# Redistribution of the selective-scan steps around the next group's attention phase, with the matching DMA and decay loop bounds

A Trainium2 kernel in raw Bass, reviewed for correctness before it was run.

## The reference

~~~python
import numpy as np
import jax
import jax.numpy as jnp
def _softmax(x, axis=-1):
    return jax.nn.softmax(x, axis=axis)
def _gelu(x):
    return jax.nn.gelu(x, approximate=True)
def _silu(x):
    return jax.nn.silu(x)
def _sigmoid(x):
    return jax.nn.sigmoid(x)
def _layernorm(x, axis=-1, eps=1e-05):
    m = jnp.mean(x, axis=axis, keepdims=True)
    v = jnp.var(x, axis=axis, keepdims=True)
    return (x - m) / jnp.sqrt(v + eps)
def _scatter_add(tgt, idx, src, axis=0):
    return tgt.at[idx].add(src)
def _segment_sum(src, seg, n):
    return jax.ops.segment_sum(src, seg, n)
kernel_name = 'mk_perceiver_d1_seqx_r2_0f4abe'
def setup_inputs(seed: int=0):
    np.random.seed(seed)
    _w = jnp.asarray
    def _rec_inputs():
        import jax
        import jax.numpy as jnp
        _rk = jax.random.key(seed)
        x = 7.22e-05 + 1 * jax.random.normal(jax.random.fold_in(_rk, 1), (16, 64, 512), jnp.float32)
        _lenS = 64 - jax.random.randint(jax.random.fold_in(_rk, 7), (16,), 0, max(1, 64 // 4) + 1, jnp.int32)
        _lenS2 = 512 - jax.random.randint(jax.random.fold_in(_rk, 8), (16,), 0, max(1, 512 // 4) + 1, jnp.int32)
        _ctx_1024P = jax.random.normal(jax.random.fold_in(_rk, 11), (16, 16, 512), jnp.float32)
        _ctx_1024c = jax.random.dirichlet(jax.random.fold_in(_rk, 511), 0.3 * jnp.ones((16,), jnp.float32), (16, 512))
        _ctx_1024t = jnp.einsum('bsk,bkd->bsd', _ctx_1024c, _ctx_1024P)
        _ctx_1024t = _ctx_1024t * jax.lax.rsqrt(jnp.mean(jnp.square(_ctx_1024t)) + 1e-12) * 0.953939
        ctx_1024 = 4.13588e-05 + 0.999923 * (_ctx_1024t + 0.3 * jax.random.normal(jax.random.fold_in(_rk, 611), (16, 512, 512), jnp.float32))
        return (x, ctx_1024)
    x, ctx_1024 = _rec_inputs()
    def _L0_xattn_setup():
        import jax, jax.numpy as jnp
        import numpy as np
        H = 16
        DK = 64
        D_MODEL = 512
        key = jax.random.key(seed)
        ks = jax.random.split(key, 9)
        B, T, D = (4, 1024, D_MODEL)
        scale = 1.0 / np.sqrt(D)
        return {'Q': jax.random.normal(ks[0], (B, T, D), dtype=jnp.float32), 'K': jax.random.normal(ks[1], (B, T, D), dtype=jnp.float32), 'V': jax.random.normal(ks[2], (B, T, D), dtype=jnp.float32), 'Wq': jax.random.normal(ks[3], (D, D), dtype=jnp.float32) * scale, 'bq': jax.random.normal(ks[4], (D,), dtype=jnp.float32) * scale, 'Wk': jax.random.normal(ks[5], (D, D), dtype=jnp.float32) * scale, 'bk': jax.random.normal(ks[6], (D,), dtype=jnp.float32) * scale, 'Wv': jax.random.normal(ks[7], (D, D), dtype=jnp.float32) * scale, 'bv': jax.random.normal(ks[8], (D,), dtype=jnp.float32) * scale}
    _L0_xattn_all = _L0_xattn_setup()
    _L0_xattn_in = {k: v for k, v in _L0_xattn_all.items() if k in ('Wq', 'bq', 'Wk', 'bk', 'Wv', 'bv')}
    del _L0_xattn_all
    def _L0_attn_setup():
        import jax, jax.numpy as jnp
        import numpy as np
        D_MODEL = 512
        D_STATE = 16
        D_CONV = 4
        EXPAND = 2
        D_INNER = D_MODEL * EXPAND
        BATCH = 4
        SEQLEN = 2048
        def _selective_scan(xc, delta, A, B, C, D):
            batch, seqlen, d_inner = xc.shape
            d_state = A.shape[1]
            def step(h, inp):
                x_t, dt, B_t, C_t = inp
                A_disc = jnp.exp(dt[:, :, None] * A[None])
                h = A_disc * h + dt[:, :, None] * B_t[:, None, :] * x_t[:, :, None]
                y_t = jnp.einsum('bds,bs->bd', h, C_t) + D[None, :] * x_t
                return (h, y_t)
            h0 = jnp.zeros((batch, d_inner, d_state), xc.dtype)
            xs = (jnp.swapaxes(xc, 0, 1), jnp.swapaxes(delta, 0, 1), jnp.swapaxes(B, 0, 1), jnp.swapaxes(C, 0, 1))
            _, ys = jax.lax.scan(step, h0, xs)
            return jnp.swapaxes(ys, 0, 1)
        key = jax.random.key(seed)
        ks = jax.random.split(key, 10)
        s = 1.0 / np.sqrt(D_MODEL)
        si = 1.0 / np.sqrt(D_INNER)
        return {'x': jax.random.normal(ks[0], (BATCH, SEQLEN, D_MODEL), jnp.float32), 'x_proj_w': jax.random.normal(ks[1], (D_INNER, D_MODEL), jnp.float32) * s, 'dt_proj_w': jax.random.normal(ks[2], (D_INNER, D_MODEL), jnp.float32) * s, 'dt_proj_b': jax.random.normal(ks[3], (D_INNER,), jnp.float32) * 0.1, 'A_log': jax.random.normal(ks[4], (D_INNER, D_STATE), jnp.float32), 'D': jnp.ones((D_INNER,), jnp.float32), 'B_proj_w': jax.random.normal(ks[5], (D_STATE, D_MODEL), jnp.float32) * s, 'C_proj_w': jax.random.normal(ks[6], (D_STATE, D_MODEL), jnp.float32) * s, 'conv_w': jax.random.normal(ks[7], (D_INNER, 1, D_CONV), jnp.float32) * 0.5, 'conv_b': jax.random.normal(ks[8], (D_INNER,), jnp.float32) * 0.1, 'out_proj_w': jax.random.normal(ks[9], (D_MODEL, D_INNER), jnp.float32) * si}
    _L0_attn_all = _L0_attn_setup()
    _L0_attn_in = {k: v for k, v in _L0_attn_all.items() if k in ('x_proj_w', 'dt_proj_w', 'dt_proj_b', 'A_log', 'D', 'B_proj_w', 'C_proj_w', 'conv_w', 'conv_b', 'out_proj_w')}
    del _L0_attn_all
    def _L0_ffn_setup():
        import jax, jax.numpy as jnp
        import numpy as np
        TOP_K = 4
        N_GROUP = 4
        TOPK_GROUP = 2
        ROUTED_SCALING = 1.0
        def _route(x_flat, gate_weight, e_bias):
            T = x_flat.shape[0]
            E = gate_weight.shape[0]
            logits = jnp.einsum('th,eh->te', x_flat, gate_weight)
            scores = jax.nn.sigmoid(logits)
            scores_for_choice = scores + e_bias[None, :]
            grp = scores_for_choice.reshape(T, N_GROUP, E // N_GROUP)
            top2, _ = jax.lax.top_k(grp, 2)
            group_scores = top2.sum(axis=-1)
            _, group_idx = jax.lax.top_k(group_scores, TOPK_GROUP)
            group_mask = jax.nn.one_hot(group_idx, N_GROUP, dtype=scores.dtype).sum(axis=1)
            score_mask = jnp.repeat(group_mask, E // N_GROUP, axis=1)
            tmp_scores = jnp.where(score_mask > 0, scores_for_choice, 0.0)
            _, topk_idx = jax.lax.top_k(tmp_scores, TOP_K)
            topk_weight = jnp.take_along_axis(scores, topk_idx, axis=1)
            denom = topk_weight.sum(axis=-1, keepdims=True) + 1e-20
            topk_weight = topk_weight / denom * ROUTED_SCALING
            return (topk_idx, topk_weight)
        key = jax.random.key(seed)
        k1, k2, k3, k4, k5 = jax.random.split(key, 5)
        B, S, H, I, E = (1, 1024, 512, 256, 16)
        hidden_states = jax.random.normal(k1, (B, S, H), dtype=jnp.float32)
        gate_weight = jax.random.normal(k2, (E, H), dtype=jnp.float32) * (1.0 / np.sqrt(H))
        e_bias = jnp.zeros((E,), dtype=jnp.float32)
        gate_proj = jax.random.normal(k3, (E, I, H), dtype=jnp.float32) * 0.02
        up_proj = jax.random.normal(k4, (E, I, H), dtype=jnp.float32) * 0.02
        down_proj = jax.random.normal(k5, (E, H, I), dtype=jnp.float32) * 0.02
        return {'hidden_states': hidden_states, 'gate_weight': gate_weight, 'e_bias': e_bias, 'gate_proj': gate_proj, 'up_proj': up_proj, 'down_proj': down_proj}
    _L0_ffn_all = _L0_ffn_setup()
    _L0_ffn_in = {k: v for k, v in _L0_ffn_all.items() if k in ('gate_weight', 'e_bias', 'gate_proj', 'up_proj', 'down_proj')}
    del _L0_ffn_all
    return {'x': x, 'ctx_1024': ctx_1024, 'L0_xattn_Wq': _L0_xattn_in['Wq'], 'L0_xattn_bq': _L0_xattn_in['bq'], 'L0_xattn_Wk': _L0_xattn_in['Wk'], 'L0_xattn_bk': _L0_xattn_in['bk'], 'L0_xattn_Wv': _L0_xattn_in['Wv'], 'L0_xattn_bv': _L0_xattn_in['bv'], 'L0_attn_x_proj_w': _L0_attn_in['x_proj_w'], 'L0_attn_dt_proj_w': _L0_attn_in['dt_proj_w'], 'L0_attn_dt_proj_b': _L0_attn_in['dt_proj_b'], 'L0_attn_A_log': _L0_attn_in['A_log'], 'L0_attn_D': _L0_attn_in['D'], 'L0_attn_B_proj_w': _L0_attn_in['B_proj_w'], 'L0_attn_C_proj_w': _L0_attn_in['C_proj_w'], 'L0_attn_conv_w': _L0_attn_in['conv_w'], 'L0_attn_conv_b': _L0_attn_in['conv_b'], 'L0_attn_out_proj_w': _L0_attn_in['out_proj_w'], 'L0_ffn_gate_weight': _L0_ffn_in['gate_weight'], 'L0_ffn_e_bias': _L0_ffn_in['e_bias'], 'L0_ffn_gate_proj': _L0_ffn_in['gate_proj'], 'L0_ffn_up_proj': _L0_ffn_in['up_proj'], 'L0_ffn_down_proj': _L0_ffn_in['down_proj']}
def reference(x, ctx_1024, L0_xattn_Wq, L0_xattn_bq, L0_xattn_Wk, L0_xattn_bk, L0_xattn_Wv, L0_xattn_bv, L0_attn_x_proj_w, L0_attn_dt_proj_w, L0_attn_dt_proj_b, L0_attn_A_log, L0_attn_D, L0_attn_B_proj_w, L0_attn_C_proj_w, L0_attn_conv_w, L0_attn_conv_b, L0_attn_out_proj_w, L0_ffn_gate_weight, L0_ffn_e_bias, L0_ffn_gate_proj, L0_ffn_up_proj, L0_ffn_down_proj):
    import jax
    import jax.numpy as jnp
    def _L0_xattn_ref(Q, K, V, Wq, bq, Wk, bk, Wv, bv):
        import jax, jax.numpy as jnp
        import numpy as np
        H = 16
        DK = 64
        D_MODEL = 512
        B = Q.shape[0]
        def proj(x, W, b):
            y = jnp.einsum('btd,ed->bte', x, W) + b
            return y.reshape(B, -1, H, DK).transpose(0, 2, 1, 3)
        q = proj(Q, Wq, bq)
        k = proj(K, Wk, bk)
        v = proj(V, Wv, bv)
        scores = jnp.einsum('bhqd,bhkd->bhqk', q, k) / jnp.sqrt(jnp.float32(DK))
        attn = jax.nn.softmax(scores, axis=-1)
        out = jnp.einsum('bhqk,bhkd->bhqd', attn, v)
        return out.transpose(0, 2, 1, 3).reshape(B, -1, D_MODEL)
    def _L0_attn_ref(x, x_proj_w, dt_proj_w, dt_proj_b, A_log, D, B_proj_w, C_proj_w, conv_w, conv_b, out_proj_w):
        import jax, jax.numpy as jnp
        import numpy as np
        D_MODEL = 512
        D_STATE = 16
        D_CONV = 4
        EXPAND = 2
        D_INNER = D_MODEL * EXPAND
        BATCH = 4
        SEQLEN = 2048
        def _selective_scan(xc, delta, A, B, C, D):
            batch, seqlen, d_inner = xc.shape
            d_state = A.shape[1]
            def step(h, inp):
                x_t, dt, B_t, C_t = inp
                A_disc = jnp.exp(dt[:, :, None] * A[None])
                h = A_disc * h + dt[:, :, None] * B_t[:, None, :] * x_t[:, :, None]
                y_t = jnp.einsum('bds,bs->bd', h, C_t) + D[None, :] * x_t
                return (h, y_t)
            h0 = jnp.zeros((batch, d_inner, d_state), xc.dtype)
            xs = (jnp.swapaxes(xc, 0, 1), jnp.swapaxes(delta, 0, 1), jnp.swapaxes(B, 0, 1), jnp.swapaxes(C, 0, 1))
            _, ys = jax.lax.scan(step, h0, xs)
            return jnp.swapaxes(ys, 0, 1)
        seqlen = x.shape[1]
        x_inner = x @ x_proj_w.T
        xc = jax.lax.conv_general_dilated(jnp.swapaxes(x_inner, 1, 2), conv_w, window_strides=(1,), padding=[(D_CONV - 1, 0)], dimension_numbers=('NCH', 'OIH', 'NCH'), feature_group_count=D_INNER)
        xc = jnp.swapaxes(xc + conv_b[None, :, None], 1, 2)
        xc = jax.nn.silu(xc)
        B = x @ B_proj_w.T
        C = x @ C_proj_w.T
        delta = jax.nn.softplus(x @ dt_proj_w.T + dt_proj_b)
        A = -jnp.exp(A_log.astype(jnp.float32))
        y = _selective_scan(xc, delta, A, B, C, D)
        return y @ out_proj_w.T
    def _L0_ffn_ref(hidden_states, gate_weight, e_bias, gate_proj, up_proj, down_proj):
        import jax, jax.numpy as jnp
        import numpy as np
        TOP_K = 4
        N_GROUP = 4
        TOPK_GROUP = 2
        ROUTED_SCALING = 1.0
        def _route(x_flat, gate_weight, e_bias):
            T = x_flat.shape[0]
            E = gate_weight.shape[0]
            logits = jnp.einsum('th,eh->te', x_flat, gate_weight)
            scores = jax.nn.sigmoid(logits)
            scores_for_choice = scores + e_bias[None, :]
            grp = scores_for_choice.reshape(T, N_GROUP, E // N_GROUP)
            top2, _ = jax.lax.top_k(grp, 2)
            group_scores = top2.sum(axis=-1)
            _, group_idx = jax.lax.top_k(group_scores, TOPK_GROUP)
            group_mask = jax.nn.one_hot(group_idx, N_GROUP, dtype=scores.dtype).sum(axis=1)
            score_mask = jnp.repeat(group_mask, E // N_GROUP, axis=1)
            tmp_scores = jnp.where(score_mask > 0, scores_for_choice, 0.0)
            _, topk_idx = jax.lax.top_k(tmp_scores, TOP_K)
            topk_weight = jnp.take_along_axis(scores, topk_idx, axis=1)
            denom = topk_weight.sum(axis=-1, keepdims=True) + 1e-20
            topk_weight = topk_weight / denom * ROUTED_SCALING
            return (topk_idx, topk_weight)
        B, S, H = hidden_states.shape
        E = gate_proj.shape[0]
        x = hidden_states.reshape(-1, H).astype(jnp.float32)
        topk_idx, topk_weight = _route(x, gate_weight, e_bias)
        combine = (jax.nn.one_hot(topk_idx, E, dtype=x.dtype) * topk_weight[..., None]).sum(axis=1)
        g = jnp.einsum('th,eih->tei', x, gate_proj)
        u = jnp.einsum('th,eih->tei', x, up_proj)
        act = jax.nn.silu(g) * u
        expert_out = jnp.einsum('tei,ehi->teh', act, down_proj)
        y = jnp.einsum('teh,te->th', expert_out, combine)
        return y.reshape(B, S, H)
    x = x + _L0_xattn_ref(_layernorm(x, axis=-1), ctx_1024, ctx_1024, L0_xattn_Wq, L0_xattn_bq, L0_xattn_Wk, L0_xattn_bk, L0_xattn_Wv, L0_xattn_bv)
    x = x + _L0_attn_ref(_layernorm(x, axis=-1), L0_attn_x_proj_w, L0_attn_dt_proj_w, L0_attn_dt_proj_b, L0_attn_A_log, L0_attn_D, L0_attn_B_proj_w, L0_attn_C_proj_w, L0_attn_conv_w, L0_attn_conv_b, L0_attn_out_proj_w)
    x = x + _L0_ffn_ref(_layernorm(x, axis=-1), L0_ffn_gate_weight, L0_ffn_e_bias, L0_ffn_gate_proj, L0_ffn_up_proj, L0_ffn_down_proj)
    return x
_drawn_inputs = setup_inputs
def setup_inputs(seed=0):
    import zlib
    import numpy as np
    out = dict(_drawn_inputs(seed))
    spreads = {'L0_attn_D': (1.0, 0.2), 'L0_ffn_e_bias': (0.0, 0.8)}
    factors = {'L0_xattn_bq': 3.773,
     'L0_xattn_bk': 8.0,
     'L0_ffn_gate_weight': 8.0,
     'L0_ffn_gate_proj': 8.0,
     'L0_ffn_up_proj': 8.0,
     'L0_ffn_down_proj': 8.0}
    for name, (base, spread) in spreads.items():
        noise = np.random.default_rng([zlib.crc32(name.encode()), seed]).standard_normal(out[name].shape)
        drawn = base * np.exp(spread * noise) if base else spread * noise
        out[name] = jnp.asarray(drawn.astype(out[name].dtype))
    for name, factor in factors.items():
        out[name] = (out[name] * factor).astype(out[name].dtype)
    return out
~~~

## The kernel before

This version passed the check below.

Parts that the change does not touch are left out, as marked.

~~~python
from contextlib import ExitStack
import concourse.bass as bass
from concourse import mybir
ALU = mybir.AluOpType
ACT = mybir.ActivationFunctionType
F32 = mybir.dt.float32
F32R = mybir.dt.float32r
AX_X = mybir.AxisListType.X
P = 128
D = 512
DC = D // P
T = 64
NB = 16
S_CTX = 512
KEYS = S_CTX // 2
KC = KEYS // P
G = 4
GB = NB // G
GT = GB * T
NT = GT // P
NU = 2 * GB
TI = T // 2
H = 8
DH = D // H
Q = H * TI
QB = Q // P
DI = 1024
NBK = DI // P
NS = 16
SW = NBK * GT
TAPS = 4
E = 16
TOPK = 4
I = 256
IC = I // P
NG = 4
PIECES = 2
RAW = 5
CA = G - 1
JA = E * CA
JOBS = JA + E
SCAN_FROM = 4
SCAN_JOBS = 39
OUT_JOB = SCAN_FROM + SCAN_JOBS + 1
BK_PER_NORM = 512 // (NT * P)
EPS = 1e-5
RESET = 1e30
C_BQ = 0
C_BV = C_BQ + DC
C_DTB = C_BV + DC
C_CW = C_DTB + NBK
C_CB = C_CW + NBK * TAPS
C_D = C_CB + NBK
C_A = C_D + NBK
C_BK = C_A + NBK * NS
C_EB = C_BK + DC * H
C_T4 = C_EB + E
C_T16 = C_T4 + NG * NG
C_ID = C_T16 + E * E
C_END = C_ID + P
# ... lines 61 to 77 left out
SCAN_PARTS = 4
STATS_UNIT = 3
def scan_parts(j):
    return [(q // SCAN_PARTS, q % SCAN_PARTS) for q in range(SCAN_PARTS, NS * SCAN_PARTS)
            if SCAN_FROM + (q - SCAN_PARTS) * SCAN_JOBS // ((NS - 1) * SCAN_PARTS) == j]
def perceiver_block(nc, x, ctx_t, ctx_n, wq_t, wk, wv_t, xp_t, dt_t, bc_t, ow_t, gate_t,
                    eg_t, eu_t, ed_t, params, bc_dram, out):
    with ExitStack() as es:
        def sb(name, cols, dtype=F32, stack=es):
            return stack.enter_context(nc.sbuf_tensor(name, [P, cols], dtype))
        def sem(name):
            return es.enter_context(nc.semaphore(name))
# ... lines 90 to 93 left out
        sb8 = nrm_[0:H, 0:NU * Q].rearrange("p (u h i) -> p u h i", u=NU, h=H)
        bcT = nrm_[0:2 * NS, 0:GT]
        comb_ = sb("comb", G * NT * E)
        xT_ = sb("normed_t", DC * GT)
# ... lines 98 to 124 left out
        with ExitStack() as early:
            ctx_ = sb("ctx", 2 * (DC * KEYS + KC * D), stack=early)
            ctxT = [ctx_[:, s * 2048:s * 2048 + 1024].rearrange("p (c k) -> p c k", c=DC) for s in range(2)]
            ctxN = [ctx_[:, s * 2048 + 1024:s * 2048 + 2048].rearrange("p (j d) -> p j d", j=KC) for s in range(2)]
            w_ = sb("attn_weights", 3 * DC * D, stack=early)
            wq, wkt, wv = (w_[:, k * 2048:(k + 1) * 2048].rearrange("p (c d) -> p c d", c=DC) for k in range(3))
            pp_ = sb("probs", 4 * QB * KEYS, stack=early)
            prob = [pp_[:, s * 512:(s + 1) * 512].rearrange("p (b k) -> p b k", b=QB) for s in range(2)]
            probT = [pp_[:, 1024 + s * 512:1536 + s * 512].rearrange("p (j q) -> p j q", j=KC) for s in range(2)]
            qT_ = sb("q_t", DC * GT, stack=early)
            qT = qT_[:, :].rearrange("p (m t) -> p m t", m=DC)
            del_0 = sb("delta_even", SW, stack=early)
            u_0 = sb("u_even", SW, stack=early)
            XP = GB * (T + TAPS - 1)
            xi_ = sb("conv_in", 2 * 2 * XP, stack=early)
            xi = [xi_[:, s * 2 * XP:(s + 1) * 2 * XP].rearrange("p (k t) -> p k t", t=T + TAPS - 1) for s in range(2)]
            bcw_ = sb("bc_weights", DC * 2 * NS, stack=early)
            bcw = bcw_[:, :].rearrange("p (c n) -> p c n", c=DC)
            QT_ = sb("queries_ctx", NU * DC * Q, stack=early)
            QT = QT_[:, :].rearrange("p (u c q) -> p u c q", u=NU, c=DC)
            dtw = QT_[:, 0:4096].rearrange("p (c n) -> p c n", c=DC)
            xp = QT_[:, 4096:8192].rearrange("p (c n) -> p c n", c=DC)
            sp_tmp = QT_[:, 0:SW]
            th_tmp = QT_[:, SW:2 * SW]
        del_s = [del_0[:, :], del_1[:, :]]
        u_s = [u_0[:, :], u_1[:, :]]
        dlt, u = ([a.rearrange("p (k t) -> p k t", k=NBK) for a in v] for v in (del_s, u_s))
        raw = [sb(f"raw_w{q}", 1024)[:, :] for q in range(3)]
        def gate_up_slot(s):
            return [[sb(f"w_{n}{p}_{s}", 1024, F32R)[:, :].rearrange("p (c i) -> p c i", c=DC) for p in range(PIECES)]
                    for n in ("hi", "lo")]
        def input_slot(s):
            return [sb(f"x_{n}_{s}", DC * GT, F32R)[:, :] for n in ("hi", "lo")]
        def down_slot(s):
            return sb(f"w_down_{s}", IC * D)[:, :].rearrange("p (i d) -> p i d", i=IC)
        w_gu = [gate_up_slot(0)]
        xm = [input_slot(0), input_slot(1)]
        hid = [sb(f"hidden_{s}", IC * GT)[:, :] for s in range(2)]
        w_dn = [down_slot(0)]
        w_gu.append(gate_up_slot(1))
        xm.append(input_slot(2))
        w_dn.append(down_slot(1))
        raw += [sb(f"raw_w{q}", 1024)[:, :] for q in range(3, RAW)]
        rank_ = sb("rank_scratch", 2 * NT * E * E)
        rk1, rk2 = (rank_[:, k * NT * E * E:(k + 1) * NT * E * E] for k in range(2))
        bank = [es.enter_context(nc.psum_tensor(f"bank{i}", [P, 512], F32)) for i in range(8)]
        X = [(bank[0], bank[1]), (bank[2], bank[3])]
        Y = [(bank[4], bank[5]), (bank[6], bank[7])]
        par_in = sem("params_in")
        x_in = sem("x_in")
        xr_in = sem("x_rest_in")
        sw_in = sem("small_w_in")
        wq_in = sem("wq_in")
        wk_in = sem("wk_in")
        wv_in = sem("wv_in")
        ctxT_in = [sem(f"ctx_t_in{s}") for s in range(2)]
        ctxN_in = [sem(f"ctx_n_in{s}") for s in range(2)]
        dtw_in = sem("dt_w_in")
        xpw_in = sem("xp_w_in")
        ow_in = sem("out_w_in")
        raw_in = [sem(f"raw_w_in{q}") for q in range(RAW)]
        down_in = [sem(f"down_w_in{s}") for s in range(2)]
        bc_in = [sem(f"bc_in{s}") for s in range(2)]
        bc_out = sem("bc_written")
        out_done = sem("out_done")
        act_step = sem("act_step")
        dve_step = sem("dve_step")
        aexp = sem("a_exp")
        ones_rdy = sem("constants_ready")
        pad_rdy = sem("conv_pads_ready")
        var_rdy = sem("var_ready")
        std_rdy = sem("std_ready")
        nrm_rdy = sem("norm_ready")
        a_full = sem("bankA_full")
        a_free = sem("bankA_free")
        d_full = sem("bankD_full")
        d_free = sem("bankD_free")
        sb8_rdy = sem("qbk_ready")
        q_full = sem("ctx_queries_full")
        q_free = sem("ctx_queries_copied")
        s_full = sem("scores_full")
        nm_rdy = sem("neg_max_ready")
        p_exp = sem("probs_exp")
        sum_rdy = sem("sum_inverted")
        p_nrm = sem("probs_normed")
        t_full = sem("probsT_full")
        t_copied = sem("probsT_copied")
        x1_rdy = sem("attn_added")
        bc_rdy = sem("bc_ready")
        conv_done = sem("conv_done")
        sp_rdy = sem("softplus_ready")
        tanh_rdy = sem("tanh_ready")
        dl_rdy = sem("delta_ready")
        ys_rdy = sem("y_started")
        da_rdy = sem("decay_ready")
        scan_rd = sem("decay_read")
        step_done = sem("scan_step_done")
        w_hi_rdy = sem("w_hi_ready")
        w_rdy = sem("w_split")
        xt_rdy = sem("experts_x_t_ready")
        xm_rdy = sem("experts_x_split")
        lg_rdy = sem("logits_ready")
        x_full = sem("x_pair_full")
        x_free = sem("x_pair_free")
        th_rdy = sem("tanh_gate_ready")
        h_rdy = sem("hidden_ready")
        y_full = sem("y_pair_full")
        y_free = sem("y_pair_free")
        out_rdy = sem("out_ready")
        SOFT = 2
        TAIL = 2
        LEAD = 4
        NORM_A = DC // BK_PER_NORM
        QPAIRS = DC * DC // 2
        ATTN_A = DC + 2 * NU + DC
        PROJ_A = 1 + NBK
        GROUP_A = 2 * NORM_A + ATTN_A + PROJ_A
        CONV_JOBS = [NORM_A + ATTN_A + NORM_A + 1 + NBK // 2 + g * GROUP_A for g in range(G)]
        class Count:
            n = 0
        def ctx_read(n):
            return NORM_A + n // NU * GROUP_A + DC + 2 * (n % NU + 1)
        block = es.enter_context(nc.Block())
        @block.sync
        def _(sp):
            def load_ctx_t(n):
                if n < G * NU:
                    if n >= 2:
                        sp.wait_ge(s_full, n - 1)
                    sp.dma_start(ctxT[n % 2], ctx_t[n // 2, n % 2].rearrange("(c p) k -> p c k", p=P))\
                      .then_inc(ctxT_in[n % 2], 16)
            def load_ctx_n(n):
                if n < G * NU:
                    if n >= 2:
                        sp.wait_ge(a_full, ctx_read(n - 2))
                    rows = ctx_n[n // 2].rearrange("(j p two) d -> two p j d", p=P, two=2)
                    sp.dma_start(ctxN[n % 2], rows[n % 2]).then_inc(ctxN_in[n % 2], 16)
            def load_proj(g):
                sp.wait_ge(x1_rdy, g + 1)
                sp.dma_start(dtw, dt_t.rearrange("(c p) n -> p c n", p=P)).then_inc(dtw_in, 16)
                sp.dma_start(xp, xp_t.rearrange("(c p) n -> p c n", p=P)).then_inc(xpw_in, 16)
            def store_bc(g):
                sp.wait_ge(bc_rdy, g + 1)
                sp.dma_start(bc_dram[g], bcT).then_inc(bc_out, 16)
                sp.wait_ge(bc_out, 16 * (g + 1))
            def load_bc(k):
                if k >= 2:
                    sp.wait_ge(step_done, k - 1)
                src = bc_dram[k // NS].rearrange("(w s) t -> s w t", w=2)[k % NS]
                sp.dma_start(bcs[k % 2], src.unsqueeze(0).to_broadcast([P, 2, GT])).then_inc(bc_in[k % 2], 16)
            def load_raw(q):
                if q < 2 * E * PIECES:
                    if q >= RAW:
                        sp.wait_ge(w_rdy, q - RAW + 1)
                    elif q == 0:
                        sp.wait_ge(x1_rdy, G)
                    elif q == 3:
                        sp.wait_ge(ys_rdy, G)
                    w = (eg_t, eu_t)[q % 2][q // 2 % E]
                    sp.dma_start(raw[q % RAW].rearrange("p (c i) -> p c i", c=DC),
                                 w.rearrange("(c p) i -> p c i", p=P)).then_inc(raw_in[q % RAW], 16)
            def load_down(k):
                if k < 2 * E:
                    if k == 1:
                        sp.wait_ge(ys_rdy, G)
                    elif k >= 2:
                        sp.wait_ge(y_full, y_item(last_job(k - 2)) + 1)
                    sp.dma_start(w_dn[k % 2], ed_t[k % E].rearrange("(c p) d -> p c d", p=P)).then_inc(down_in[k % 2], 16)
            def store_out(first, end, ready):
                sp.wait_ge(out_rdy, ready)
                sp.dma_start(out[first * P:end * P].rearrange("(n p) d -> p n d", p=P), xs[:, first:end, :])\
                  .then_inc(out_done, 16)
            sp.dma_start(par[:, :], params).then_inc(par_in, 16)
            x_v = x.rearrange("(n p) d -> p n d", p=P)
            sp.dma_start(xs[:, 0:NT, :], x_v[:, 0:NT, :]).then_inc(x_in, 16)
            sp.dma_start(wq, wq_t.rearrange("(c p) e -> p c e", p=P)).then_inc(wq_in, 16)
            sp.dma_start(wkt, wk.rearrange("(c p) e -> p c e", p=P)).then_inc(wk_in, 16)
            load_ctx_t(0)
            load_ctx_t(1)
            load_ctx_n(0)
            sp.dma_start(wv, wv_t.rearrange("(c p) e -> p c e", p=P)).then_inc(wv_in, 16)
            sp.dma_start(xs[:, NT:, :], x_v[:, NT:, :]).then_inc(xr_in, 16)
            sp.dma_start(bcw, bc_t.rearrange("(c p) e -> p c e", p=P)).then_inc(sw_in, 16)
            sp.dma_start(gwt, gate_t.rearrange("(c p) e -> p c e", p=P)).then_inc(sw_in, 16)
            sp.dma_start(ow, ow_t.rearrange("(k p) d -> p k d", p=P)).then_inc(ow_in, 16)
            for n in range(1, NU + 1):
                load_ctx_t(n + 1)
                load_ctx_n(n)
            load_proj(0)
            store_bc(0)
            load_bc(0)
            load_bc(1)
            for g in range(G - 1):
                for s in range(LEAD):
                    load_bc(g * NS + s + 2)
                for k in range(NU):
                    n = (g + 1) * NU + k + 1
                    load_ctx_t(n + 1)
                    load_ctx_n(n)
                    load_bc(g * NS + LEAD + k + 2)
                for s in range(LEAD + NU + 2, LEAD + NU + TAIL + 2):
                    load_bc(g * NS + s)
                load_proj(g + 1)
                for s in range(LEAD + NU + TAIL + 2, NS):
                    load_bc(g * NS + s)
                if g + 1 == G - 1:
                    load_raw(0)
                    load_raw(1)
                    load_raw(2)
                    load_down(0)
                store_bc(g + 1)
                load_bc((g + 1) * NS)
                load_bc((g + 1) * NS + 1)
            for q in range(3, RAW + PIECES):
                load_raw(q)
            load_down(1)
            load_bc((G - 1) * NS + 2)
            for j in range(-1, JOBS):
                for k, p in splits(j):
                    load_raw(k * PIECES + p + RAW)
                if j >= 1 and last_job(job(j - 1)[0]) == j - 1:
                    load_down(job(j - 1)[0] + 2)
                for state, part in scan_parts(j):
                    if part == SCAN_PARTS - 1 and state + 2 < NS:
                        load_bc((G - 1) * NS + state + 2)
            store_out(0, CA * NT, 1)
            store_out(CA * NT, G * NT, 2)
            sp.wait_ge(out_done, 32)
        @block.tensor
        def _(pe):
            ja, jd, norms = Count(), Count(), Count()
            def job_a():
                if ja.n >= 2:
                    pe.wait_ge(a_free, ja.n - 1)
                ja.n += 1
                return bank[6 + (ja.n - 1) % 2]
            def job_d():
                if jd.n >= 2:
                    pe.wait_ge(d_free, jd.n - 1)
                jd.n += 1
                return bank[4 + (jd.n - 1) % 2]
            def norm_transposes(first, n):
                norms.n += 1
                pe.wait_ge(nrm_rdy, norms.n)
                for c0 in range(0, DC, BK_PER_NORM):
                    b = job_a()
                    for c in range(BK_PER_NORM):
                        for t in range(n):
                            mm = pe.transpose(b[:, (c * n + t) * P:(c * n + t + 1) * P],
                                              nrm[:, first + t, (c0 + c) * P:(c0 + c + 1) * P], ident)
                    mm.then_inc(a_full, 1)
            def attn_prep(g):
                if g == 0:
                    pe.wait_ge(wq_in, 16)
                pe.wait_ge(a_free, ja.n)
                for m in range(DC):
                    b = job_a()
                    for c in range(DC):
                        mm = pe.matmul(b[:, 0:GT], wq[:, c, m * P:(m + 1) * P], xT[:, c, :],
                                       start=(c == 0), stop=(c == DC - 1))
                    mm.then_inc(a_full, 1)
                pe.wait_ge(a_free, ja.n)
                b = job_d()
                for m in range(DC):
                    mm = pe.matmul(b[0:H, 0:GT], par[:, C_BK + m * H:C_BK + (m + 1) * H], qT[:, m, :],
                                   start=(m == 0), stop=(m == DC - 1))
                mm.then_inc(d_full, 1)
                if g == 0:
                    pe.wait_ge(wk_in, 16)
                for c in range(DC):
                    for mp in range(DC // 2):
                        n = g * QPAIRS + c * DC // 2 + mp
                        if n >= 2:
                            pe.wait_ge(q_free, n - 1)
                        pair = X[n % 2]
                        for k in range(2):
                            m = 2 * mp + k
                            for hh in range(2):
                                r = slice(hh * DH, (hh + 1) * DH)
                                mm = pe.matmul(pair[hh][:, k * GT:(k + 1) * GT], wkt[r, m, c * P:(c + 1) * P],
                                               qT[r, m, :], start=True, stop=True)
                        mm.then_inc(q_full, 1)
                pe.wait_ge(q_free, (g + 1) * QPAIRS)
                pe.wait_ge(sb8_rdy, g + 1)
            def scores(g, k):
                n = g * NU + k
                pe.wait_ge(ctxT_in[n % 2], 16 * (n // 2 + 1))
                if n >= 2:
                    pe.wait_ge(p_exp, n - 1)
                for qb in range(QB):
                    o = bank[n % 2][:, qb * KEYS:(qb + 1) * KEYS]
                    for c in range(DC):
                        pe.matmul(o, QT[:, k, c, qb * P:(qb + 1) * P], ctxT[n % 2][:, c, :], start=(c == 0), stop=False)
                    mm = pe.matmul(o, sb8[:, k, qb * 4:(qb + 1) * 4, :], ones8[0:H, :].to_broadcast([H, KEYS]),
                                   start=False, stop=True)
                mm.then_inc(s_full, 1)
            def probs_t(g, k):
                n = g * NU + k
                pe.wait_ge(p_nrm, n + 1)
                if n >= 2:
                    pe.wait_ge(t_copied, n - 1)
                for j in range(KC):
                    for qb in range(QB):
                        mm = pe.transpose(bank[2 + n % 2][:, j * Q + qb * P:j * Q + (qb + 1) * P],
                                          prob[n % 2][:, qb, j * P:(j + 1) * P], ident)
                mm.then_inc(t_full, 1)
            def weighted_ctx(g, k):
                n = g * NU + k
                pe.wait_ge(t_copied, n + 1)
                pe.wait_ge(ctxN_in[n % 2], 16 * (n // 2 + 1))
                for half in range(2):
# ... lines 436 to 469 left out
            def projections(g):
# ... lines 471 to 474 left out
                for c in range(DC):
                    mm = pe.matmul(b[0:2 * NS, 0:GT], bcw[:, c, :], xT[:, c, :], start=(c == 0), stop=(c == DC - 1))
                mm.then_inc(a_full, 1)
                for w, landed in ((dtw, dtw_in), (xp, xpw_in)):
# ... lines 479 to 486 left out
            def out_proj(g):
                if g == 0:
                    pe.wait_ge(ow_in, 16)
                pe.wait_ge(step_done, NS * (g + 1))
                for t in range(NT):
                    b = job_d()
# ... lines 493 to 551 left out
            def last_out_proj():
                b = y_pair(y_item(OUT_JOB) - 1)
                pe.wait_ge(step_done, NS * G)
                for t in range(NT):
                    for k in range(NBK):
# ... lines 557 to 585 left out
        def _(act):
# ... lines 587 to 606 left out
            def attn_prep(g):
                for m in range(DC):
                    b = job_a()
                    o = qT[:, m, :].rearrange("p (b two i) -> p b i two", two=2, i=TI)
                    act.activation(o, b[:, 0:GT].rearrange("p (b i two) -> p b i two", two=2, i=TI), ACT.Identity,
                                   bias=par[:, C_BQ + m:C_BQ + m + 1], scale=DH ** -0.5).then_inc(a_free, 1)
                lead = list(range(2, LEAD + 2)) if g > 0 else []
                if len(lead) > DC:
                    scan_decay(g - 1, lead.pop(0))
# ... lines 616 to 659 left out
            def proj_bc(g):
                b = job_a()
                act.activation(bcT, b[0:2 * NS, 0:GT], ACT.Copy).then_inc(a_free, 1)
                act.wait_ge(a_free, ja.n)
                act.nop().then_inc(bc_rdy, 1)
# ... lines 665 to 680 left out
                    ins = act.activation(u[g % 2][:, k, :], b[:, kk * GT:(kk + 1) * GT], ACT.Identity,
                                         bias=par[:, C_CB + k:C_CB + k + 1], scale=par[:, w:w + 1])
                ins.then_inc(a_free, 1)
            def softplus(g):
                act.wait_ge(a_free, CONV_JOBS[g])
                step(act.activation(sp_tmp, del_s[g % 2], ACT.Abs))
                step(act.activation(sp_tmp, sp_tmp, ACT.Exp, scale=-1.0))
                act.activation(sp_tmp, sp_tmp, ACT.Ln, bias=1.0).then_inc(sp_rdy, 1)
            def silu(g):
                act.wait_ge(conv_done, (g + 1) * NBK // 2)
                act.activation(th_tmp, u_s[g % 2], ACT.Tanh, scale=0.5).then_inc(tanh_rdy, 1)
            def y_start(g):
                act.wait_ge(dl_rdy, g + 1)
                if g > 0:
                    act.wait_ge(d_full, (g + 1) * (1 + NT) + g * NT)
                for k in range(NBK):
                    ins = act.activation(acc[:, k, :], th_tmp[:, k * GT:(k + 1) * GT], ACT.Copy,
                                         scale=par[:, C_D + k:C_D + k + 1])
                ins.then_inc(ys_rdy, 1)
                act.wait_ge(ys_rdy, g + 1)
            def scan_decay(g, j, first=0, end=NBK):
                n = g * NS + j
                if j == 0 and first == 0:
                    act.wait_ge(dl_rdy, g + 1)
                if n >= 2 and first == 0:
                    act.wait_ge(scan_rd, n - 1)
                for k in range(first, end):
                    c = C_A + k * NS + j
                    ins = act.activation(dA[n % 2][:, k * GT:(k + 1) * GT], dlt[g % 2][:, k, :], ACT.Exp,
                                         scale=par[:, c:c + 1])
                if end == NBK:
                    ins.then_inc(da_rdy, 1)
            def attention_units(g):
                for k in range(NU):
                    n = g * NU + k
                    if n == STATS_UNIT:
                        norm_std((G - 1) * NT, mv1_, rstd1, NT)
                    exps(n)
                    if g > 0:
                        scan_decay(g - 1, LEAD + k + 2, 0, NBK // 2)
                    normalise(n)
                    if k >= 1:
                        keep_ctx(k - 1)
                    if g > 0:
                        scan_decay(g - 1, LEAD + k + 2, NBK // 2)
                    copy_probs(n)
                keep_ctx(NU - 1)
            def split_hi(k, p):
                q = k * PIECES + p
                act.wait_ge(raw_in[q % RAW], 16 * (q // RAW + 1))
                if k >= 2:
                    act.wait_ge(x_full, x_item(last_job(k - 2)) + 1)
                act.activation(w_gu[k % 2][0][p].rearrange("p c i -> p (c i)"), raw[q % RAW], ACT.Copy).then_inc(w_hi_rdy, 1)
            def prepare(c):
                n = x_item(first_job(c)) - 2
                act.wait_ge(x_full, n + 1)
                for k in range(2):
                    ins = act.activation(xT_[:, k * 512:(k + 1) * 512], X[n % 2][k][:, :], ACT.Copy)
                    ins = act.activation(xm[c % CA][0][:, k * 512:(k + 1) * 512], X[n % 2][k][:, :], ACT.Copy)
                ins.then_inc(xt_rdy, 1)
                if c + 1 < CA:
                    norm_std(NT)
                act.wait_ge(x_full, n + 2)
                act.activation(lgs[c], X[(n + 1) % 2][0][:, 0:NT * E], ACT.Exp, scale=-1.0).then_inc(lg_rdy, 1)
            def gate_tanh(j):
                n = x_item(j)
                act.wait_ge(x_full, n + 1)
                if j >= 2:
                    act.wait_ge(y_full, y_item(j - 2) + 1)
                act.activation(hid[j % 2], X[n % 2][0][:, :], ACT.Tanh, scale=0.5).then_inc(th_rdy, 1)
            def projections(g):
                late = list(range(LEAD + NU + TAIL + 1, NS)) if g > 0 else []
                norm_std(NT)
                if g + 1 == G:
                    norm_std(NT)
                norm_copy(xT, NT)
                proj_bc(g)
                for k in range(0, NBK, 2):
                    proj_dt(g, k)
                    if late:
                        scan_decay(g - 1, late.pop(0))
                assert not late
                if SOFT == 0:
                    softplus(g)
                for k in range(0, NBK, 2):
                    proj_x(g, k)
                    if k == 2 * (SOFT - 1):
                        softplus(g)
                if g == G - 1:
                    prepare(0)
                    for p in range(PIECES):
                        split_hi(0, p)
                silu(g)
                if g + 1 < G:
                    norm_copy(xT, NT)
            act.wait_ge(par_in, 16)
            act.activation(par[:, C_A:C_A + NBK * NS], par[:, C_A:C_A + NBK * NS], ACT.Exp).then_inc(aexp, 1)
            act.wait_ge(ones_rdy, 1)
            norm_std(NT, mv1_, rstd1)
            norm_copy(xT, NT)
            attn_prep(0)
            attention_units(0)
            attn_end()
            projections(0)
            for g in range(G - 1):
                scan_decay(g, 0)
                scan_decay(g, 1)
                y_start(g)
                attn_prep(g + 1)
                attention_units(g + 1)
                for s in range(LEAD + NU + 2, LEAD + NU + TAIL + 1):
                    scan_decay(g, s)
                attn_end()
                projections(g + 1)
            scan_decay(G - 1, 0)
            scan_decay(G - 1, 1)
            y_start(G - 1)
            for j in range(-1, JOBS):
                if j >= 0 and j + 1 < JOBS and first_job(job(j + 1)[2]) == j + 1:
                    prepare(job(j + 1)[2])
                if j == -1:
                    gate_tanh(0)
                for k, p in splits(j):
                    split_hi(k, p)
                if 0 < j + 1 < JOBS:
                    gate_tanh(j + 1)
                if j == -1:
                    scan_decay(G - 1, 2)
                if j == OUT_JOB + 1:
                    norm_std(NT)
                for state, part in scan_parts(j):
                    if part == 1 and state + 2 < NS:
                        scan_decay(G - 1, state + 2)
        @block.vector
        def _(dve):
            jd, chain, norms, stats = Count(), Count(), Count(), Count()
            def step(ins):
                chain.n += 1
                ins.then_inc(dve_step, 1)
                dve.wait_ge(dve_step, chain.n)
            def job_d():
                jd.n += 1
                dve.wait_ge(d_full, jd.n)
                return bank[4 + (jd.n - 1) % 2]
            def norm_stats(tile0, n, var=mv_, std=rstd, first=0):
                for t in range(n):
                    step(dve.bn_stats(st_[:, 6 * t:6 * t + 6], xs[:, tile0 + t, :]))
                for t in range(n):
                    ins = dve.bn_aggr(var[:, 2 * (first + t):2 * (first + t) + 2], st_[:, 6 * t:6 * t + 6])
                stats.n += 1
                ins.then_inc(var_rdy, 1)
                dve.wait_ge(std_rdy, stats.n)
                step(dve.reciprocal(std[:, first:first + n], std[:, first:first + n]))
            def norm_apply(tile0, slot, var=mv_, std=rstd, first=0):
                for t in range(NT):
                    q = first + t
                    ins = dve.tensor_scalar(nrm[:, slot + t, :], xs[:, tile0 + t, :], var[:, 2 * q:2 * q + 1],
                                            std[:, q:q + 1], ALU.subtract, ALU.mult)
                norms.n += 1
                ins.then_inc(nrm_rdy, 1)
                dve.wait_ge(nrm_rdy, norms.n)
            def norm(tile0, slot):
                norm_stats(tile0, NT)
                norm_apply(tile0, slot)
            def key_bias(g):
                b = job_d()
                dve.wait_ge(bc_out, 16 * g) if g else None
                v = b[0:H, 0:GT].rearrange("p (u i) -> p u i", u=NU).unsqueeze(2).to_broadcast([H, NU, H, TI])
                m = ident[0:H, 0:H].unsqueeze(1).unsqueeze(3).to_broadcast([H, NU, H, TI])
                dve.tensor_tensor(sb8, v, m, ALU.mult).then_inc(d_free, 1)
                dve.wait_ge(d_free, jd.n)
                dve.nop().then_inc(sb8_rdy, 1)
            def neg_max(n):
                dve.wait_ge(s_full, n + 1)
                dve.tensor_reduce(nmax[:, n % 2 * QB:(n % 2 + 1) * QB],
                                  bank[n % 2][:, :].rearrange("p (b k) -> p b k", b=QB), AX_X, ALU.max,
                                  negate=True).then_inc(nm_rdy, 1)
            def add_tiles(g):
                for t in range(NT):
                    b = job_d()
                    tile = xs[:, g * NT + t, :]
                    dve.tensor_tensor(tile, tile, b[:, :], ALU.add).then_inc(d_free, 1)
                dve.wait_ge(d_free, jd.n)
            def conv(g, k0):
                n = g * NBK // 2 + k0 // 2
                dve.wait_ge(a_free, CONV_JOBS[g] + k0 // 2 + 1)
                for q in range(TAPS - 1):
                    for kk in range(2):
                        k = k0 + kk
                        v = u[g % 2][:, k, :].rearrange("p (b t) -> p b t", b=GB)
                        w = par[:, C_CW + k * TAPS + q:C_CW + k * TAPS + q + 1]
                        src = xi[n % 2][:, kk * GB:(kk + 1) * GB, q:q + T]
                        ins = dve.scalar_tensor_tensor(out=v, in0=src, scalar=w, in1=v, op0=ALU.mult, op1=ALU.add)
                    if q < TAPS - 2:
                        step(ins)
                ins.then_inc(conv_done, 1)
            def scan_inputs(g):
                d = del_s[g % 2]
                dve.wait_ge(sp_rdy, g + 1)
                step(dve.scalar_tensor_tensor(out=d, in0=d, scalar=0.0, in1=sp_tmp, op0=ALU.max, op1=ALU.add))
                dve.wait_ge(tanh_rdy, g + 1)
                step(dve.scalar_tensor_tensor(out=th_tmp, in0=th_tmp, scalar=1.0, in1=u_s[g % 2],
                                              op0=ALU.add, op1=ALU.mult))
                step(dve.scalar_tensor_tensor(out=u_s[g % 2], in0=th_tmp, scalar=0.5, in1=d,
                                              op0=ALU.mult, op1=ALU.mult))
                first = dlt[g % 2].rearrange("p k (b t) -> p (k b) t", t=T)[:, :, 0:1]
                dve.memset(first, RESET).then_inc(dl_rdy, 1)
                dve.wait_ge(dl_rdy, g + 1)
            def invert_sums(n):
                dve.wait_ge(p_exp, n + 1)
                rs = rsum[:, n % 2 * QB:(n % 2 + 1) * QB]
                dve.reciprocal(rs, rs).then_inc(sum_rdy, 1)
            def scan_step(g, j, unit=None, parts=range(SCAN_PARTS)):
                n = g * NS + j
                h = hs_[:, :]
                h3 = h.rearrange("p (k t) -> p k t", k=NBK)
                bs, cs = (bcs[n % 2][:, w, :].unsqueeze(1).to_broadcast([P, NBK, GT]) for w in range(2))
                if 0 in parts:
                    dve.wait_ge(bc_in[n % 2], 16 * (n // 2 + 1))
                    step(dve.tensor_tensor(h3, u[g % 2], bs, ALU.mult))
                if unit is not None:
# ... lines 902 to 1013 left out
            dve.wait_ge(aexp, 1)
            step(dve.tensor_scalar(par[:, C_A:C_A + NBK * NS], par[:, C_A:C_A + NBK * NS], -1.0, None, ALU.mult))
            dve.wait_ge(x_in, 16)
            norm_stats(0, NT, mv1_, rstd1)
# ... lines 1018 to 1034 left out
            for g in range(G - 1):
                for s in range(LEAD):
                    if s == LEAD - 2:
                        key_bias(g + 1)
                    if s > 0:
                        scan_step(g, s)
                for k in range(NU):
                    n = (g + 1) * NU + k
                    neg_max(n)
                    scan_step(g, LEAD + k, n)
                for s in range(TAIL):
                    scan_step(g, LEAD + NU + s)
                add_tiles(g + 1)
                dve.nop().then_inc(x1_rdy, 1)
# ... lines 1049 to 1051 left out
                else:
                    prepare_norm(0)
                for s in range(LEAD + NU + TAIL, NS):
                    scan_step(g, s)
                for k in range(0, NBK, 2):
# ... lines 1057 to 1093 left out
def kernel(**inputs):
# ... lines 1095 to 1125 left out
    for name, v in data.items():
        v = np.ascontiguousarray(v)
        arrays[f"in_{name}"] = v
        args.append(nc.dram_tensor(f"in_{name}", v.shape, F32, kind="ExternalInput").ap())
    args.append(nc.dram_tensor("bc_scratch", (G, 2 * NS, GT), F32, kind="Internal").ap())
    args.append(nc.dram_tensor("out_0", (G * GT, D), F32, kind="ExternalOutput").ap())
# ... lines 1132 to 1135 left out
~~~

## The change

The change moves one more scan step of group `g` into the period where the next group's queries are prepared, by raising `LEAD` from 4 to 5. The attention units and the tail then carry later states, so only one state of the sixteen is left to run after the attention output has been added. Two loop bounds, one on the sync queue and one on ScalarE, are capped at `NS` so that the longer lead does not run past a group's last state. The arithmetic is the same; only the interleaving of the scan with attention differs.

~~~diff
--- before.py
+++ after.py
@@ -232,9 +232,9 @@
         y_free = sem("y_pair_free")
         out_rdy = sem("out_ready")
         SOFT = 2
         TAIL = 2
-        LEAD = 4
+        LEAD = 5
         NORM_A = DC // BK_PER_NORM
         QPAIRS = DC * DC // 2
         ATTN_A = DC + 2 * NU + DC
         PROJ_A = 1 + NBK
@@ -321,9 +321,9 @@
                     n = (g + 1) * NU + k + 1
                     load_ctx_t(n + 1)
                     load_ctx_n(n)
                     load_bc(g * NS + LEAD + k + 2)
-                for s in range(LEAD + NU + 2, LEAD + NU + TAIL + 2):
+                for s in range(LEAD + NU + 2, min(NS, LEAD + NU + TAIL + 2)):
                     load_bc(g * NS + s)
                 load_proj(g + 1)
                 for s in range(LEAD + NU + TAIL + 2, NS):
                     load_bc(g * NS + s)
@@ -787,9 +787,9 @@
                 scan_decay(g, 1)
                 y_start(g)
                 attn_prep(g + 1)
                 attention_units(g + 1)
-                for s in range(LEAD + NU + 2, LEAD + NU + TAIL + 1):
+                for s in range(LEAD + NU + 2, min(NS, LEAD + NU + TAIL + 1)):
                     scan_decay(g, s)
                 attn_end()
                 projections(g + 1)
             scan_decay(G - 1, 0)
~~~

## The check

The check is the build for the chip, then a run in the instruction-level simulator with its race detector on. The run must end, and the outputs must be finite and agree with the reference within bounds. The ways it can end:

A. it passes
B. a data race: two accesses to the same memory (SBUF, PSUM or DRAM) that nothing orders, a PSUM bank conflict among them
C. a semaphore race: a wait that different increments can meet, or an increment or clear that is not ordered with a wait and can change what the wait sees
D. deadlock or hang: instructions wait on each other for ever, whether the build finds the cycle, the simulator stops, or the run times out
E. NaN or inf turns up in an output or on the way
F. wrong values: finite, but they differ from the reference by more than the check allows
G. a read of memory that was never written or still holds another tile's data, or an access out of bounds
H. the build refuses the kernel: no space, an operand or instruction that the hardware rules do not allow, or a check of the builder such as low-precision accumulation
I. the chip stops the program with an error

## The review, before the run

The constants are `NS = 16`, `NU = 8`, `TAIL = 2` and `DC = 4`, so `LEAD + NU + TAIL` goes from 14 to 15.

**Coverage of the sixteen states, for each g in 0..2**
- VectorE: state 0 falls outside the lead loop (`if s > 0`). The lead runs 1..4, the units `LEAD + k` run 5..12, the tail runs 13 and 14, and `range(15, 16)` runs 15. Each appears once, in order.
- ScalarE: 0 and 1 come first. `list(range(2, LEAD + 2))` gives 2..6, the units `LEAD + k + 2` give 7..14, and `range(15, min(16, 16))` gives 15. `late = range(16, 16)` is empty, so `assert not late` holds.
- Sync: 0 and 1 come first, then 2..6 and 7..14. `range(15, min(16, 17))` gives 15, and the final `range(17, 16)` is empty. Without the cap, `load_bc(g * NS + 16)` would have fetched the next group's row before its `store_bc`. The cap prevents that.

**The newly live branch**
`if len(lead) > DC: scan_decay(g - 1, lead.pop(0))` was dead with four entries and now fires with five. It issues state 2 right after the `qT` copies and leaves four entries, the same count the omitted loop consumed before. Its wait, `scan_rd >= n - 1`, needs only state 0 to have been read. State 0's read needs decay 0, earlier on ScalarE, and `load_bc(0)`, earlier on sync. PE already has its `a_free` increments from the `qT` copies, so this wait closes no cycle.

**Deadlock in the lead**
`key_bias` now precedes state 3 instead of state 2. It waits on `d_full` from a PE matmul issued before the query pairs, which needs the `qT` copies. With one pop per `c`, decay 5 waits for state 3, and therefore for `key_bias`. PE has already issued that bias matmul, so the chain drains. Decay 6 waits for state 4, which precedes `neg_max` of unit 0 and needs no score.

**Units**
Unit k pairs step `LEAD + k` with decay `LEAD + k + 2` and load `LEAD + k + 2`. These offsets follow `LEAD`, so the distance between producer and consumer is unchanged. The `ctxT` and `ctxN` loads keep their place relative to the unit.

**Tail**
Decay 15, before `attn_end`, waits for state 13 to be read. State 13 is the first tail step and comes before `add_tiles`. State 14 needs decay 14 from unit 7 and `load_bc(14)`, which waits for state 12, the step of unit 7. `load_bc(15)` waits for state 13, as it did before. `load_proj(g + 1)` follows it and waits for `x1_rdy`, which does not depend on state 15. State 15 on VectorE follows the norm, whose `std_rdy` comes from ScalarE after decay 15 is issued. No loop is found.

**Buffer reuse**
- `dA[n % 2]` is guarded by `scan_rd`, and `bcs[k % 2]` by `step_done >= k - 1`. Both use the absolute state number, so the parity shift relative to the units is harmless.
- `sb8` and `bcT` share `nrm_`. `key_bias` still waits on `bc_out`, and its `d_full` wait follows the earlier PE transposes.
- `QT_` shares space with `dtw`, `xp`, `sp_tmp` and `th_tmp`. Query copies still follow `y_start` on ScalarE, and weight loads still follow `x1_rdy`.
- `dlt` and `u` alternate by group, and moving decay 15 earlier only shortens the life of `dlt`.

**Semaphore totals**
`scan_rd`, `da_rdy`, `step_done` and `bc_in` receive the same number of increments per group. The job counts in `CONV_JOBS` and `ctx_read` do not contain `LEAD`.

**Numerics, shapes and space**
The same instructions run on the same operands in the same state order, and no allocation changes. The last group uses `SCAN_FROM` and is untouched.

**Least trusted place**
The omitted part of ScalarE's `attn_prep`, where the other `lead` entries are popped, deserves the least trust. It must accept the sequence 3..6. The visible guard against `DC` indicates one pop per `c`, which fits.

Chances: A 93%, B 2%, C 1%, D 3%, E 0.2%, F 0.4%, G 0.2%, H 0.1%, I 0.1%.

Forecast: A

## The result

The version passed the check.

## An earlier try

An earlier version of this change produced NaN or inf:

~~~text
NonfiniteError: dt.float32@delta_even_set+1792:[[2048, 128], [1, 256]]_acted has 144 nonfinite elements, 0.439453125%
~~~

From that version to this one:

~~~diff
--- before.py
+++ after.py
@@ -226,20 +226,20 @@
         lg_rdy = sem("logits_ready")
         x_full = sem("x_pair_full")
         x_free = sem("x_pair_free")
         th_rdy = sem("tanh_gate_ready")
         h_rdy = sem("hidden_ready")
         y_full = sem("y_pair_full")
         y_free = sem("y_pair_free")
         out_rdy = sem("out_ready")
         SOFT = 2
-        TAIL = 4
-        LEAD = 4
+        TAIL = 2
+        LEAD = 5
         NORM_A = DC // BK_PER_NORM
         QPAIRS = DC * DC // 2
         ATTN_A = DC + 2 * NU + DC
         PROJ_A = 1 + NBK
         GROUP_A = 2 * NORM_A + ATTN_A + PROJ_A
         CONV_JOBS = [NORM_A + ATTN_A + NORM_A + 1 + NBK // 2 + g * GROUP_A for g in range(G)]
         class Count:
             n = 0
         def ctx_read(n):
@@ -316,19 +316,19 @@
             load_bc(1)
             for g in range(G - 1):
                 for s in range(LEAD):
                     load_bc(g * NS + s + 2)
                 for k in range(NU):
                     n = (g + 1) * NU + k + 1
                     load_ctx_t(n + 1)
                     load_ctx_n(n)
                     load_bc(g * NS + LEAD + k + 2)
-                for s in range(LEAD + NU + 2, LEAD + NU + TAIL + 2):
+                for s in range(LEAD + NU + 2, min(NS, LEAD + NU + TAIL + 2)):
                     load_bc(g * NS + s)
                 load_proj(g + 1)
                 for s in range(LEAD + NU + TAIL + 2, NS):
                     load_bc(g * NS + s)
                 if g + 1 == G - 1:
                     load_raw(0)
                     load_raw(1)
                     load_raw(2)
                     load_down(0)
@@ -782,19 +782,19 @@
             attention_units(0)
             attn_end()
             projections(0)
             for g in range(G - 1):
                 scan_decay(g, 0)
                 scan_decay(g, 1)
                 y_start(g)
                 attn_prep(g + 1)
                 attention_units(g + 1)
-                for s in range(LEAD + NU + 2, LEAD + NU + TAIL + 1):
+                for s in range(LEAD + NU + 2, min(NS, LEAD + NU + TAIL + 1)):
                     scan_decay(g, s)
                 attn_end()
                 projections(g + 1)
             scan_decay(G - 1, 0)
             scan_decay(G - 1, 1)
             y_start(G - 1)
             for j in range(-1, JOBS):
                 if j >= 0 and j + 1 < JOBS and first_job(job(j + 1)[2]) == j + 1:
                     prepare(job(j + 1)[2])
~~~

## Which parts matter

Each of these was run through the same check:

- the change without its part at lines 236 to 236 (from `LEAD = 4`) of the kernel before: passed the check
- the change without its part at lines 325 to 325 (from `for s in range(LEAD + NU + 2, LEAD + NU + TAIL + 2):`) of the kernel before: produced NaN or inf ("NonfiniteError: bc_scratch has 65536 nan elements, 100%")
- the change without its part at lines 791 to 791 (from `for s in range(LEAD + NU + 2, LEAD + NU + TAIL + 1):`) of the kernel before: passed the check

## Why

**The sync cap carries the change.** With `LEAD = 5`, `NU = 8` and `TAIL = 2`, the old bound `LEAD + NU + TAIL + 2` is 17. Without the cap, `range(15, 17)` calls `load_bc(g * NS + 15)` and then `load_bc(g * NS + 16)`.

For g = 0 the second call has k = 16, so `bc_dram[k // NS]` is row 1. Its wait, `sp.wait_ge(step_done, k - 1)`, asks only for 15 finished steps. `store_bc(1)` comes later on the same queue, so that row has not been written.

The run without this cap shows exactly that: "bc_scratch has 65536 nan elements, 100%". The broadcast source is P × 2 × GT = 128 × 2 × 256 = 65536 elements. With the cap the range holds 15 alone, and state 0 of the next group is loaded only after `store_bc(g + 1)`.

**The ScalarE cap does nothing at these values.** `LEAD + NU + TAIL + 1` is already 16, so `range(15, 16)` is the same with or without `min(NS, ...)`. The run without it passed.

**The earlier try shows what that bound protects.** With `TAIL = 4`, `LEAD = 4` and no cap, the ScalarE range is `range(14, 17)`, so `scan_decay(g, 16)` runs. In it, `c = C_A + k * NS + j` becomes `C_A + (k + 1) * NS`.
- For k = 0..6 this is the next block's decay rate, which VectorE has made negative.
- For k = 7 it is `C_A + 128`, which is `C_BK`, a key-bias column.

The message names offset 1792 = 7 × 256, which is k = 7. In each block of 256 columns the delta tile holds `RESET` (1e30) at GB = 4 positions per partition. A positive key bias times 1e30 goes to infinity in Exp. The 144 nonfinite elements are then 4 positions on 36 partitions. That the 36 are the partitions with a positive bias is inferred, because the packing of `params` is left out.

**Every state is still handled once.**
- VectorE: state 0 is not issued by the loops shown; the lead runs 1..4, the units 5..12, the tail 13 and 14, and the last loop 15.
- ScalarE: 0 and 1, the lead list 2..6, the units 7..14, then 15. `late` is empty, so `assert not late` holds.
- Sync: 0 and 1, then 2..6, 7..14 and 15.

**The waits stay closed.** `if len(lead) > DC:` becomes true for the first time and issues decay 2 after the `qT` copies. It needs `scan_rd` at 1 within the group, that is, state 0 read. Decay 15 needs state 13 read, which is the first tail step and comes before `add_tiles(g + 1)`. `key_bias(g + 1)` now stands before state 3. Its bias matmul is issued on PE before the query pairs, so decay 5, which waits for state 3, does not hold it up.

**Reuse is keyed to the state number.** `dA[n % 2]` is guarded by `scan_rd` and `bcs[k % 2]` by `step_done`. Neither depends on which attention unit runs alongside.

**What the evidence does not settle.** The rest of ScalarE's `attn_prep`, part of `scan_step` and the place of state 0 on VectorE are left out. That they accept the longer lead rests on the pass. Values such as `TAIL = 3`, where the ScalarE cap would matter, or `LEAD = 6` were not run.

## On a chip

The pass says nothing about whether the longer lead saves time; no timing is shown. The decays rely on `ACT.Exp`, which the Trainium skill's "ScalarE: Activation LUTs" page describes as a table fit measured up to 165 ULP off, so the numerical margin on a chip is not shown here.

## The review in hindsight

The review was right. The deciding step was listing the states on all three engines with `LEAD + NU + TAIL` at 15, which gave each of the sixteen exactly once, apart from state 0 on VectorE, whose place is in the omitted code.

Its sentence "Without the cap, `load_bc(g * NS + 16)` would have fetched the next group's row before its `store_bc`. The cap prevents that." was confirmed by the run without that cap, which read unwritten `bc_scratch`.

It also picked out the newly live branch `if len(lead) > DC:` and closed it with the `scan_rd` wait.

One small gap remains. It wrote `range(15, min(16, 16))` for ScalarE but did not say that this cap changes nothing at these constants, so the two caps look equally needed. The run without the ScalarE cap passed, and the arithmetic already on the page shows why.

## What to carry to other kernels

When a constant shifts work between phases of a software pipeline, list the indices each engine issues and check that every engine covers the same set once. An end bound with a prefetch distance in it can overrun while another engine's bound still fits: here the sync bound reached 17 while ScalarE's stopped at 16. An index past the last state need not leave its buffer: it can name the next group's row before it is written, or the next field of a packed parameter tile.
